# A change to a kernel

A Trainium2 kernel in raw Bass. Each change is traced through the code before it is run; then its result is given, and at the end why.

## The inputs

From the reference program:

~~~python
kernel_name = 'mk_vit_tower_postln_d1_tok_img768_r4_80e2cc'
~~~

The reference program's inputs, by name, type and shape:

~~~text
x: float32 [32, 3, 96, 96]
L0_tok_W: float32 [192, 768]
L0_tok_b: float32 [192]
L0_attn_qv_w: float32 [192, 384]
L0_attn_k_w: float32 [192, 192]
L0_attn_proj_w: float32 [192, 192]
L0_attn_proj_b: float32 [192]
L0_attn_ln_g: float32 [192]
L0_attn_ln_b: float32 [192]
L0_attn_fc1_w: float32 [192, 48]
L0_attn_fc1_b: float32 [48]
L0_attn_fc2_w: float32 [48, 24]
L0_attn_fc2_b: float32 [24]
L0_ffn_ln1_g: float32 [192]
L0_ffn_ln1_b: float32 [192]
L0_ffn_qkv_w: float32 [192, 576]
L0_ffn_qkv_b: float32 [576]
L0_ffn_proj_w: float32 [192, 192]
L0_ffn_proj_b: float32 [192]
L0_ffn_ln2_g: float32 [192]
L0_ffn_ln2_b: float32 [192]
L0_ffn_gate_w: float32 [192, 8]
L0_ffn_w1: float32 [8, 192, 768]
L0_ffn_b1: float32 [8, 768]
L0_ffn_w2: float32 [8, 768, 192]
L0_ffn_b2: float32 [8, 192]
~~~

## The kernel

This version passes the check below. Parts that the changes do not touch are left out, as marked.

~~~python
from contextlib import ExitStack
import concourse.bass as bass
from concourse import mybir
ALU = mybir.AluOpType
ACT = mybir.ActivationFunctionType
F32 = mybir.dt.float32
F16 = mybir.dt.float16
BF16 = mybir.dt.bfloat16
AX_X = mybir.AxisListType.X
B, N, C = 32, 36, 192
NREF = 10
BM = B - NREF
HEADS, HD = 12, 16
JB = 3
T = JB * N
NT = -(-B // JB)
NTOK = NT * T
MT = -(-BM // JB)
KF = 6
HF = C // 2
E1, E2 = C // 4, C // 8
STEPS = 3
EXP, HID = 8, 768
HJ = HID // 128
EPS = 1e-5
SCALE = float(HD) ** -0.5
COS_EPS = 1e-8
FIRST_REF = BM * N - (MT - 1) * T
LAST = B * N - (NT - 1) * T
CHUNKS = [(0, 4), (4, 4), (8, 3)]
P = 128
ET = B * N // P
EC = 3
NC = ET // EC
PASSES = ((0, 0), (0, 1), (1, 0))
PIECES = 3 + 3 * EXP
BAR = 2.0 ** 15
V_TOKB, V_APB, V_ALG, V_ALB, V_FPB = range(5)
G_DIFF, G_LN1, G_LN2 = range(3)
def vit_kernel(nc, d, out):
    with ExitStack() as ctx:
        def sb(name, shape, dt=F32):
            return ctx.enter_context(nc.sbuf_tensor(name, shape, dt))
        def sem(name):
            return ctx.enter_context(nc.semaphore(name))
        bank = [ctx.enter_context(nc.psum_tensor(f"bank{i}", [128, 512], F32)) for i in range(8)]
# ... lines 47 to 62 left out
        wvp = sb("wvph", [HF, 2, 2, C], F16), sb("wvpl", [HF, 2, 2, C], BF16)
# ... lines 64 to 69 left out
        ident = sb("ident", [P, P])
# ... lines 71 to 85 left out
        mask = sb("mask", [T, MT])
        mask2 = sb("mask2", [T, MT])
        gbd = sb("gbd", [HF, 2, HF])
        xs_all = sb("xs", [P, NT, C])
        xs = xs_all[0:T]
# ... lines 91 to 101 left out
        yb = sb("yb", [T, 2, C])
# ... lines 103 to 107 left out
        rstd1 = sb("rstd1", [T, 4])
        fbias = sb("fbias", [T, C])
        h1 = xs
        hb = sb("hb", [T, 2, C])
        x1 = sb("x1", [T, 2, C])
        def at(place, n, rows, dt=F32):
            v = spare[0:rows, place:place + (n if dt == F32 else n // 2)]
            return v if dt == F32 else v.bitcast(dt)
        x1T = at(4680, 2 * T, HF).rearrange("p (f t) -> p f t", f=2)
        x1Th = at(4896, 4 * T, HF, F16).rearrange("p (b f t) -> p b f t", b=2, f=2)
        x1Tl = at(5112, 4 * T, HF, BF16).rearrange("p (b f t) -> p b f t", b=2, f=2)
        aoTh = at(5328, 2 * T, HF, F16).rearrange("p (f t) -> p f t", f=2)
        aoTl = at(5436, 2 * T, HF, BF16).rearrange("p (f t) -> p f t", f=2)
        qkT = at(2592, 6 * T, 128).rearrange("p (a g t) -> p a g t", a=2, g=3)
        qkh = at(3240, 6 * T, 128, F16).rearrange("p (a g t) -> p a g t", a=2, g=3)
        qkl = at(3564, 6 * T, 128, BF16).rearrange("p (a g t) -> p a g t", a=2, g=3)
        v2h = at(3888, 2 * HEADS * (HD + 1), T, F16).rearrange("p (b u d) -> p b u d", b=2, u=HEADS)
        v2l = at(4092, 2 * HEADS * (HD + 1), T, BF16).rearrange("p (b u d) -> p b u d", b=2, u=HEADS)
        s_max = sb("s_max", [T, HEADS])
        prob = spare[0:T, 0:HEADS * T].rearrange("p (u m) -> p u m", u=HEADS)
        nmax = sb("nmax", [T, HEADS])
        prec = sb("prec", [T, HEADS])
        pTh = at(1296, HEADS * T, T, F16).rearrange("p (u m) -> p u m", u=HEADS)
        pTl = at(1944, HEADS * T, T, BF16).rearrange("p (u m) -> p u m", u=HEADS)
        ao = spare[0:T, 4296:4680].rearrange("p (b c) -> p b c", b=2)
        base = sb("base", [T, 2, C])
        xn = sb("xn", [T, 2, C])
        xnT = hT
# ... lines 136 to 145 left out
        NH = 4
# ... lines 147 to 150 left out
        res_dram = nc.dram_tensor("res_dram", [NTOK, C], F32, kind="Internal").ap()
        SCR = MT
        scratch = nc.dram_tensor("scratch", [SCR, JB * HEADS * N * HD], F32, kind="Internal").ap()
# ... lines 154 to 162 left out
        S = {}
        for name in ("tok_psum h_ready hT_psum hT_ready e1_psum e1_ready ex_psum sq_ready nrm_ready "
                     "exn_ready rb_psum cos_ready th_ready k_psum k_ready g_psum g_ready wqg_psum wqg_ready "
                     "xs_ready xT_psum xT_ready qT_psum qv_psum qp_ready vm_ready qTm_ready r_psum rm_ready o_psum "
# ... lines 167 to 174 left out
        NI = STEPS * MT
        def weights(q, low):
            if q < 2:
                return wqk[low][:, q].rearrange("p k c -> p (k c)"), stage[0:HF, q % 2, 0:4 * C]
            if q == 2:
                return wvp[low][:].rearrange("p a k c -> p (a k c)"), stage[0:HF, q % 2, 0:4 * C]
            e, k = (q - 3) // 3, q % 3
            if k < 2:
                return (w1h, w1l)[low][:, e, k, :], stage[0:HF, q % 2, 0:HID]
            return (w2h, w2l)[low][:, e].rearrange("p j c -> p (j c)"), stage[:, q % 2, :]
        EARLY = ["vecs", "fc1", "fc1b", "fc2", "fc2b", "ident", "sel", "rowm", "kw", "wqT", "bdm"]
        DIFF = ["wq", "wqv", "colm", "wpa", "gains"]
        FFN = ["vbb", "qkbm", "gate", "b1", "b2", "iota8"]
# ... lines 188 to 239 left out
        def _(pe):
            def mm(o, l, r, start=True, stop=True):
                return nc.tensor.matmul(o, l, r, start=start, stop=stop)
            def turn(o, i):
                for f in range(2):
                    last = nc.tensor.transpose(o[:, f, :], i[:, f * HF:(f + 1) * HF], ident[0:T, 0:T])
                return last
            def halves(b):
                return bank[b][0:HF, 0:2 * T].rearrange("p (f t) -> p f t", f=2)
            halves2 = bank[0][0:HF, 2 * T:4 * T].rearrange("p (f t) -> p f t", f=2)
            def split_mm(o, left, right):
                n = len(left) * len(PASSES)
                for m, (k, (a, b)) in enumerate((k, ab) for k in range(len(left)) for ab in PASSES):
                    last = mm(o, left[k][a], right[k][b], m == 0, m == n - 1)
                return last
# ... lines 255 to 348 left out
            def to_columns(t):
                pe.wait_ge(S["x1_ready"], t + 1)
                turn(halves(0), x1[:, t % 2]).then_inc(S["x1T_psum"], 1)
# ... lines 352 to 356 left out
            split_mm(bank[7][0:T, 0:C], [(vbh[:, k], vbl[:, k]) for k in range(2)],
                     [(wvp[0][:, 1, k], wvp[1][:, 1, k]) for k in range(2)]).then_inc(S["fb_psum"], 1)
            to_columns(0)
            for i in range(NT + 4):
                if 0 <= i - 3 < NT:
                    t = i - 3
                    pe.wait_ge(S["aoT_ready"], t + 1)
                    pe.wait_ge(S["ao_ready"], min(t + 2, NT))
                    pe.wait_ge(S["fb_ready"], 1)
                    if t >= 1:
                        pe.wait_ge(S["res_ready"], t)
                    pe.wait_ge(S["aol_ready"], t + 1)
                    split_mm(bank[7][0:T, 0:C], [(aoTh[:, k], aoTl[:, k]) for k in range(2)],
                             [(wvp[0][:, 1, k], wvp[1][:, 1, k]) for k in range(2)]).then_inc(S["pr_psum"], 1)
                if i >= 5:
                    pe.wait_ge(S["xnT_ready"], i - 4)
                if i < NT:
                    t = i
                    pe.wait_ge(S["x1h_ready"], t + 1)
                    pe.wait_ge(S["x1l_ready"], t + 1)
                    if t >= 2:
                        pe.wait_ge(S["pTl_ready"], 4 * (t - 1))
                    x = [(x1Th[:, t % 2, k], x1Tl[:, t % 2, k]) for k in range(2)]
                    for a in range(2):
                        for g in range(3):
# ... lines 382 to 384 left out
                    split_mm(bank[0][0:T, 0:C], x, [(wvp[0][:, 0, k], wvp[1][:, 0, k]) for k in range(2)]).then_inc(S["v_psum"], 1)
                if 1 <= i <= NT:
                    t = i - 1
                    pe.wait_ge(S["p_exp"], 4 * (t + 1))
                    pe.wait_ge(S["qk_ready"], 2 * min(i + 1, NT))
                    for r in range(4):
                        if r >= 2:
                            pe.wait_ge(S["pTl_ready"], 4 * t + r - 1)
                        for g in range(3):
                            last = nc.tensor.transpose(bank[5 + r % 2][0:T, g * T:(g + 1) * T], prob[:, 3 * r + g, :], ident[0:T, 0:T])
                        last.then_inc(S["pT_psum"], 1)
                if i < NT:
                    pe.wait_ge(S["vl_ready"], i + 1)
                if i + 1 < NT:
                    to_columns(i + 1)
                if 0 <= i - 2 < NT:
                    t = i - 2
                    pe.wait_ge(S["ao_ready"], t + 1)
                    turn(halves2, ao[:, t % 2]).then_inc(S["aoT_psum"], 1)
                if i < NT:
                    pe.wait_ge(S["qkh_ready"], 2 * (i + 1))
                    pe.wait_ge(S["qkl_ready"], 2 * (i + 1))
                    if i >= 1:
                        pe.wait_ge(S["p_exp"], 4 * i)
                    for g in range(3):
                        for r in range(4):
                            rows = slice(32 * r, 32 * r + 32)
                            last = split_mm(bank[1 + r][0:T, g * T:(g + 1) * T], [(qkh[rows, 0, g], qkl[rows, 0, g])],
                                            [(qkh[rows, 1, g], qkl[rows, 1, g])])
                    last.then_inc(S["s_psum"], 1)
                if 0 <= i - 4 < NT:
                    t = i - 4
                    pe.wait_ge(S["xn_ready"], t + 1)
                    pe.wait_ge(S["x1T_ready"], min(i + 2, NT))
                    pe.wait_ge(S["aol_ready"], min(i - 1, NT))
                    turn(halves(0), xn[:, t % 2]).then_inc(S["xnT_psum"], 1)
                if 1 <= i <= NT:
                    t = i - 1
                    pe.wait_ge(S["pTl_ready"], 4 * (t + 1))
                    if t >= 2:
                        pe.wait_ge(S["res_ready"], t - 1)
                    for hh in range(HEADS):
                        last = split_mm(bank[7][0:T, hh * (HD + 1):(hh + 1) * (HD + 1)], [(pTh[:, hh], pTl[:, hh])],
                                        [(v2h[:, t % 2, hh], v2l[:, t % 2, hh])])
                    last.then_inc(S["ao_psum"], 1)
            pe.wait_ge(S["xnT_ready"], NT)
            for t in range(ET):
                for k in range(2):
                    last = mm(bank[0][:, t * EXP:(t + 1) * EXP], xnT[:, k, t * P:(t + 1) * P], gate[:, k, :], k == 0, k == 1)
            last.then_inc(S["lg_psum"], 1)
            def first(i):
                e, c = i // NC, i % NC
                cols = slice(c * EC * P, (c + 1) * EC * P)
                for j in range(HJ):
                    m = i * HJ + j
                    if m >= 4:
                        pe.wait_ge(S["hid_ready"], m - 3)
                    for n, (k, (a, b)) in enumerate((k, ab) for k in range(2) for ab in PASSES):
                        last = mm(bank[2 + m % 4][:, 0:EC * P], (w1h, w1l)[a][:, e, k, j * P:(j + 1) * P], (xnh, xnl)[b][:, k, cols],
                                  n == 0, n == 5)
                    last.then_inc(S["hid_psum"], 1)
# ... lines 446 to 479 left out
        def _(act):
            def copy(o, i):
                return nc.scalar.activation(o, i, ACT.Copy)
            def halves(b):
                return bank[b][0:HF, 0:2 * T].rearrange("p (f t) -> p f t", f=2)
# ... lines 485 to 502 left out
            def affine(o, i, which):
                for f in range(2):
                    last = nc.scalar.activation(o[:, f], i[:, f], ACT.Identity, scale=gains[:, which, 0, f:f + 1], bias=gains[:, which, 1, f:f + 1])
                return last
            for i in range(PIECES + 3):
                if i < NI:
                    act.wait_ge(S["xT_psum"], i + 1)
                    if i >= 2:
                        act.wait_ge(S["qv_psum"], i - 1)
                    if i < MT:
                        last = copy(xTs[:, i % 2], halves(0))
# ... lines 514 to 543 left out
            def columns(t):
                act.wait_ge(S["x1T_psum"], t + 1)
                if t >= 1:
                    act.wait_ge(S["x1l_ready"], t)
                affine(x1T, halves(0), G_LN1).then_inc(S["x1T_ready"], 1)
                act.wait_ge(S["x1T_ready"], t + 1)
                copy(x1Th[:, t % 2], x1T).then_inc(S["x1h_ready"], 1)
            columns(0)
            for i in range(NT + 4):
                if i < NT:
                    act.wait_ge(S["v_psum"], i + 1)
                    if i >= 2:
                        act.wait_ge(S["ao_psum"], i - 1)
                    copy(v2h[:, i % 2, :, 0:HD], bank[0][0:T, 0:C].rearrange("p (u d) -> p u d", u=HEADS)).then_inc(S["v_ready"], 1)
                    for a in range(2):
                        act.wait_ge(S["qk_ready"], 2 * i + a + 1)
                        if i >= 1 and a == 0:
                            act.wait_ge(S["s_psum"], i)
                        copy(qkh[:, a], qkT[:, a]).then_inc(S["qkh_ready"], 1)
                if 1 <= i <= NT:
                    t = i - 1
                    if t >= 1:
                        act.wait_ge(S["ao_psum"], t)
                    for r in range(4):
                        act.wait_ge(S["pT_psum"], 4 * t + r + 1)
                        copy(pTh[:, 3 * r:3 * r + 3, :].rearrange("p a b -> p (a b)"), bank[5 + r % 2][0:T, 0:3 * T]).then_inc(S["pTh_ready"], 1)
                if 0 <= i - 2 < NT:
                    act.wait_ge(S["aoT_psum"], i - 1)
                if i + 1 < NT:
                    columns(i + 1)
                if 0 <= i - 2 < NT:
                    if i >= 3:
                        act.wait_ge(S["pr_psum"], i - 2)
                    copy(aoTh, halves2).then_inc(S["aoT_ready"], 1)
                if i < NT:
                    if i >= 1:
                        act.wait_ge(S["pT_psum"], 4 * i)
                    for r in range(4):
                        act.wait_ge(S["nmax_ready"], 4 * i + r + 1)
                        for g in range(3):
                            hh = 3 * r + g
                            last = nc.scalar.activation(prob[:, hh, :], bank[1 + r][0:T, g * T:(g + 1) * T], ACT.Exp,
                                                        scale=SCALE, bias=nmax[:, hh:hh + 1])
                        last.then_inc(S["p_exp"], 1)
                if 0 <= i - 4 < NT:
                    t = i - 4
                    act.wait_ge(S["xnT_psum"], t + 1)
                    affine(xnT[:, :, t * T:(t + 1) * T], halves(0), G_LN2).then_inc(S["xnT_ready"], 1)
            def hidden(i0, i1):
                for i in range(i0, i1):
                    e = i // NC
                    for j in range(HJ):
                        m = i * HJ + j
                        act.wait_ge(S["hid_psum"], m + 1)
                        if m >= NH:
                            act.wait_ge(S["hidl_ready"], m - NH + 1)
                        nc.scalar.activation(hidf[:, m % NH], bank[2 + m % 4][:, 0:EC * P], ACT.Gelu, bias=b1[:, e, j:j + 1]).then_inc(S["hid_ready"], 1)
# ... lines 601 to 609 left out
        def _(dve):
            V = nc.vector
# ... lines 612 to 614 left out
            def link(ins):
                chain[0] += 1
                ins.then_inc(S["dve_chain"], 1)
                dve.wait_ge(S["dve_chain"], chain[0])
            def vec(v):
                return vecs[:, v, :]
            def moments(x):
                if n_ln[0]:
                    dve.wait_ge(S["var_ready"], n_ln[0])
                link(V.bn_stats(stats[0:x.shape[0]], x))
                n_ln[0] += 1
                V.bn_aggr(mv[0:x.shape[0], (n_ln[0] - 1) % 4], stats[0:x.shape[0]]).then_inc(S["var_ready"], 1)
                return n_ln[0] - 1
            def centred(o, x, n, r=rstd):
                rows = x.shape[0]
                return V.tensor_scalar(o, x, mv[0:rows, n % 4, 0:1], r[0:rows, n % 4:n % 4 + 1], ALU.subtract, ALU.mult)
# ... lines 631 to 659 left out
                V.tensor_scalar(xs[:, t], h[:, t], mask[:, t:t + 1], None, ALU.mult).then_inc(S["xs_ready"], 1)
# ... lines 661 to 699 left out
            dve.wait_ge(S["fb_psum"], 1)
            V.tensor_tensor(fbias[:], bank[7][0:T, 0:C], vec(V_FPB), ALU.add).then_inc(S["fb_ready"], 1)
            dve.wait_ge(ffn_in, 16 * len(FFN))
            first = {}
            def combine(t):
                if t < MT:
                    link(V.tensor_scalar(xs[:, t], xs[:, t], mask[:, t:t + 1], None, ALU.mult))
                    link(V.scalar_tensor_tensor(out=xs[:, t], in0=h[:, t], scalar=mask2[:, t:t + 1], in1=xs[:, t], op0=ALU.mult, op1=ALU.add))
                else:
                    link(V.tensor_scalar(xs[:, t], h[:, t], 2.0, None, ALU.mult))
                first[t] = moments(xs[:, t])
            def normalise(t):
                dve.wait_ge(S["std_ready"], first[t] + 1)
                if t >= 2:
                    dve.wait_ge(S["x1T_psum"], t - 1)
                centred(x1[:, t % 2], xs[:, t], first[t], rstd1).then_inc(S["x1_ready"], 1)
                centred(h1[:, t], xs[:, t], first[t]).then_inc(S["h1_ready"], 1)
            def high(t):
                cols = slice(t * T, (t + 1) * T)
                dve.wait_ge(S["xnT_ready"], t + 1)
                V.tensor_copy(xnh[:, :, cols], xnT[:, :, cols]).then_inc(S["xnh_ready"], 1)
            def columns_low(t):
                dve.wait_ge(S["x1h_ready"], t + 1)
                V.tensor_tensor(x1Tl[:, t % 2], x1T, x1Th[:, t % 2], ALU.subtract).then_inc(S["x1l_ready"], 1)
# ... lines 724 to 729 left out
            for i in range(NT + 3):
                second = None
                if i >= 3:
                    t = i - 3
                    dve.wait_ge(S["pr_psum"], t + 1)
                    dve.wait_ge(S["hb_ready"], t + 1)
                    V.tensor_tensor(yb[:, t % 2], bank[7][0:T, 0:C], hb[:, t % 2], ALU.add).then_inc(S["res_ready"], 1)
                    dve.wait_ge(S["res_ready"], t + 1)
                    if t >= 2:
                        dve.wait_ge(S["base_ready"], t - 1)
                    second = moments(yb[:, t % 2])
                if i < NT:
                    for a in range(2):
                        dve.wait_ge(S["qk_psum"], 2 * i + a + 1)
                        if i >= 1 and a == 0:
                            dve.wait_ge(S["qkh_ready"], 2 * i)
                            dve.wait_ge(S["qkl_ready"], 2 * i)
                        V.tensor_tensor(qkT[:, a].rearrange("p g t -> p (g t)"), bank[5 + a][:, 0:3 * T],
                                        qkbm[:, a].rearrange("p g t -> p (g t)"), ALU.add).then_inc(S["qk_ready"], 1)
                if i < NT:
                    dve.wait_ge(S["v_ready"], i + 1)
                    V.tensor_tensor(v2l[:, i % 2, :, 0:HD], bank[0][0:T, 0:C].rearrange("p (u d) -> p u d", u=HEADS),
                                    v2h[:, i % 2, :, 0:HD], ALU.subtract).then_inc(S["vl_ready"], 1)
                if 1 <= i <= NT:
                    t = i - 1
                    for r in range(4):
                        dve.wait_ge(S["pTh_ready"], 4 * t + r + 1)
                        hs = slice(3 * r, 3 * r + 3)
                        V.tensor_tensor(pTl[:, hs].rearrange("p a b -> p (a b)"), bank[5 + r % 2][0:T, 0:3 * T],
                                        pTh[:, hs].rearrange("p a b -> p (a b)"), ALU.subtract).then_inc(S["pTl_ready"], 1)
                if i + 1 < NT:
                    columns_low(i + 1)
                if 0 <= i - 2 < NT:
                    t = i - 2
                    dve.wait_ge(S["aoT_ready"], t + 1)
                    V.tensor_tensor(aoTl, halves2, aoTh, ALU.subtract).then_inc(S["aol_ready"], 1)
                if i + 2 < NT:
                    normalise(i + 2)
                if i >= 3:
                    t = i - 3
                    dve.wait_ge(S["std_ready"], second + 1)
                    if t >= 2:
                        dve.wait_ge(S["xnT_psum"], t - 1)
                    centred(xn[:, t % 2], yb[:, t % 2], second).then_inc(S["xn_ready"], 1)
                if i < NT:
                    dve.wait_ge(S["s_psum"], i + 1)
                    for r in range(4):
                        hs = slice(3 * r, 3 * r + 3)
                        link(V.tensor_reduce(s_max[:, hs], bank[1 + r][0:T, 0:3 * T].rearrange("p (u m) -> p u m", u=3), AX_X, ALU.max))
                        V.tensor_scalar(nmax[:, hs], s_max[:, hs], -SCALE, None, ALU.mult).then_inc(S["nmax_ready"], 1)
                if 1 <= i <= NT:
                    t = i - 1
                    dve.wait_ge(S["ao_psum"], t + 1)
                    if t >= 2:
                        dve.wait_ge(S["aoT_psum"], t - 1)
                    heads = bank[7][0:T, 0:HEADS * (HD + 1)].rearrange("p (u d) -> p u d", u=HEADS)
                    link(V.reciprocal(prec[:], heads[:, :, HD]))
                    V.tensor_tensor(ao[:, t % 2].rearrange("p (u d) -> p u d", u=HEADS), heads[:, :, 0:HD],
                                    prec[:, :, None].broadcast_to([T, HEADS, HD]), ALU.mult).then_inc(S["ao_ready"], 1)
                if i + 3 < NT:
                    combine(i + 3)
                if 0 <= i - 5 < NT:
                    high(i - 5)
            for t in range(NT - 2, NT):
                high(t)
            dve.wait_ge(S["lg_psum"], 1)
            link(V.tensor_copy(lg[:], bank[0][:, 0:ET * EXP].rearrange("p (t e) -> p t e", t=ET)))
            def wide(v):
                return v[:, :, None].broadcast_to([P, ET, EXP])
            def rows8(k):
                return iota8[:, k:k + 1, :].broadcast_to([P, ET, EXP])
# ... lines 801 to 818 left out
            def split(i):
                for j in range(HJ):
                    m = i * HJ + j
                    dve.wait_ge(S["hid_ready"], m + 1)
                    if i >= 2 and j == 0:
                        dve.wait_ge(S["ye_psum"], EC * (i - 1))
                    V.tensor_copy(hidh[:, i % 2, j], hidf[:, m % NH]).then_inc(S["hidh_ready"], 1)
                    dve.wait_ge(S["hidh_ready"], m + 1)
                    V.tensor_tensor(hidl[:, i % 2, j], hidf[:, m % NH], hidh[:, i % 2, j], ALU.subtract).then_inc(S["hidl_ready"], 1)
# ... lines 828 to 855 left out
        def _(pool):
            G = nc.gpsimd
            chain, n_ln = [0], [0]
            def link(ins):
                chain[0] += 1
                ins.then_inc(S["pool_chain"], 1)
                pool.wait_ge(S["pool_chain"], chain[0])
            def root(twice=False, rows=T):
                n = n_ln[0]
                k = slice(n % 4, n % 4 + 1)
                n_ln[0] += 1
                var = mv[0:rows, n % 4, 1:2]
                pool.wait_ge(S["var_ready"], n + 1)
                ve = veps[0:rows]
                link(G.tensor_scalar(ve, var, EPS, None, ALU.add))
                last = G.tensor_tensor(rstd[0:rows, k], ve, nhalf[0:rows], ALU.pow)
                if twice:
                    link(last)
                    link(G.tensor_tensor(ve, var, rstd[0:rows, k], ALU.mult))
                    link(G.tensor_tensor(ve, ve, rstd[0:rows, k], ALU.mult))
                    link(G.tensor_scalar(ve, ve, EPS, None, ALU.add))
                    link(G.tensor_tensor(ve, ve, nhalf[0:rows], ALU.pow))
                    last = G.tensor_tensor(rstd1[:, k], ve, rstd[0:rows, k], ALU.mult)
                last.then_inc(S["std_ready"], 1)
                pool.wait_ge(S["std_ready"], n + 1)
# ... lines 881 to 889 left out
            for t in range(3):
                root(twice=True)
            def low(t):
                cols = slice(t * T, (t + 1) * T)
                pool.wait_ge(S["xnh_ready"], t + 1)
                G.tensor_tensor(xnl[:, :, cols], xnT[:, :, cols], xnh[:, :, cols], ALU.subtract).then_inc(S["xnl_ready"], 1)
            for i in range(NT + 3):
                if 0 <= i - 3 < NT:
                    root()
                    t = i - 3
                    pool.wait_ge(S["res_ready"], t + 1)
                    if t >= 2:
                        pool.wait_ge(base_stored[t % 2], 16 * (t // 2))
                    G.tensor_tensor(base[:, t % 2], yb[:, t % 2], h1[:, t], ALU.add).then_inc(S["base_ready"], 1)
                if i < NT:
                    for a in range(2):
                        pool.wait_ge(S["qkh_ready"], 2 * i + a + 1)
                        if i >= 1 and a == 0:
                            pool.wait_ge(S["s_psum"], i)
                        G.tensor_tensor(qkl[:, a], qkT[:, a], qkh[:, a], ALU.subtract).then_inc(S["qkl_ready"], 1)
                if i + 3 < NT:
                    root(twice=True)
                if 0 <= i - 5 < NT:
                    low(i - 5)
                if 0 <= i - 2 < NT:
                    t = i - 2
                    pool.wait_ge(S["h1_ready"], t + 1)
                    pool.wait_ge(S["fb_ready"], 1)
                    if t >= 2:
                        pool.wait_ge(S["res_ready"], t - 1)
                    G.tensor_tensor(hb[:, t % 2], h1[:, t], fbias[:], ALU.add).then_inc(S["hb_ready"], 1)
            for t in range(NT - 2, NT):
                low(t)
            for t in range(ET):
                root(rows=P)
def kernel(**inputs):
# ... lines 926 to 929 left out
    def halves(w):
        return w.reshape(2, HF, -1).transpose(1, 0, 2)
# ... lines 932 to 977 left out
    for name, v in data.items():
        v = np.ascontiguousarray(v, dtype=np.float32)
        arrays["in_" + name] = v
        aps[name] = nc.dram_tensor("in_" + name, v.shape, F32, kind="ExternalInput").ap()
    out = nc.dram_tensor("out", (B, N, C), F32, kind="ExternalOutput").ap()
# ... lines 983 to 986 left out
~~~

## The check

Each version is built for the chip and then run in the instruction-level simulator with its race detector on. The run must end, and the outputs must be finite and agree with the reference within bounds. A version can fail by a data race, a semaphore race, a deadlock, NaN or inf, wrong values, a read of memory that it has not written, or a refusal by the build. The simulator fills memory that was never written with NaN and refuses most reads of bytes that still belong to an earlier tile. The race detector takes semaphore waits and drains, with what follows from them, as order. Queue order serves between TensorE's matmuls and transposes, except in the row-tile case below; on another engine it does not order a compute instruction's write after an earlier compute instruction's read, whatever the distance. It also counts as data races, when nothing orders them, two engines on one PSUM bank and 32-partition quadrant, reads included; two matmuls from different row tiles of one tiling mode into one bank and quadrant; and two Pool instructions in which different Q7 cores both read or both write the same 16 partitions, the cores being counted from each operand's start partition. A wait on an engine's compute instruction covers its earlier compute instructions. Most reads of SBUF or PSUM bytes last written under another tensor's name are refused, padding included.

## Change 1, to the kernel above

~~~diff
--- before.py
+++ after.py
@@ -127,8 +127,8 @@
         prob = spare[0:T, 0:HEADS * T].rearrange("p (u m) -> p u m", u=HEADS)
         nmax = sb("nmax", [T, HEADS])
         prec = sb("prec", [T, HEADS])
-        pTh = at(1296, HEADS * T, T, F16).rearrange("p (u m) -> p u m", u=HEADS)
-        pTl = at(1944, HEADS * T, T, BF16).rearrange("p (u m) -> p u m", u=HEADS)
+        pTh = at(1296, 2 * HEADS * T, T, F16).rearrange("p (b u m) -> p b u m", b=2, u=HEADS)
+        pTl = at(5544, 2 * HEADS * T, T, BF16).rearrange("p (b u m) -> p b u m", b=2, u=HEADS)
         ao = spare[0:T, 4296:4680].rearrange("p (b c) -> p b c", b=2)
         base = sb("base", [T, 2, C])
         xn = sb("xn", [T, 2, C])
@@ -163,7 +163,7 @@
         S = {}
         for name in ("tok_psum h_ready hT_psum hT_ready e1_psum e1_ready ex_psum sq_ready nrm_ready "
                      "exn_ready rb_psum cos_ready th_ready k_psum k_ready g_psum g_ready wqg_psum wqg_ready "
-                     "xs_ready xT_psum xT_ready qT_psum qv_psum qp_ready vm_ready qTm_ready r_psum rm_ready o_psum "
+                     "xs_ready hm_ready xT_psum xT_ready qT_psum qv_psum qp_ready vm_ready qTm_ready r_psum rm_ready o_psum "
                      "o_ready ocT_psum ocT_ready y_psum y_read var_ready std_ready pool_chain "
                      "fb_psum fb_ready ones_ready x1_ready h1_ready x1T_psum x1T_ready x1h_ready qk_psum qk_ready v_psum v_ready vl_ready qkh_ready qkl_ready x1l_ready aol_ready vbh_ready "
                      "s_psum nmax_ready p_exp pT_psum pTh_ready pTl_ready ao_psum ao_ready aoT_psum aoT_ready pr_psum "
@@ -358,75 +358,75 @@
                      [(wvp[0][:, 1, k], wvp[1][:, 1, k]) for k in range(2)]).then_inc(S["fb_psum"], 1)
             to_columns(0)
             for i in range(NT + 4):
-                if 0 <= i - 3 < NT:
-                    t = i - 3
-                    pe.wait_ge(S["aoT_ready"], t + 1)
-                    pe.wait_ge(S["ao_ready"], min(t + 2, NT))
-                    pe.wait_ge(S["fb_ready"], 1)
-                    if t >= 1:
-                        pe.wait_ge(S["res_ready"], t)
-                    pe.wait_ge(S["aol_ready"], t + 1)
-                    split_mm(bank[7][0:T, 0:C], [(aoTh[:, k], aoTl[:, k]) for k in range(2)],
-                             [(wvp[0][:, 1, k], wvp[1][:, 1, k]) for k in range(2)]).then_inc(S["pr_psum"], 1)
-                if i >= 5:
-                    pe.wait_ge(S["xnT_ready"], i - 4)
                 if i < NT:
-                    t = i
-                    pe.wait_ge(S["x1h_ready"], t + 1)
-                    pe.wait_ge(S["x1l_ready"], t + 1)
-                    if t >= 2:
-                        pe.wait_ge(S["pTl_ready"], 4 * (t - 1))
-                    x = [(x1Th[:, t % 2, k], x1Tl[:, t % 2, k]) for k in range(2)]
+                    pe.wait_ge(S["x1h_ready"], i + 1)
+                    pe.wait_ge(S["x1l_ready"], i + 1)
+                    if i >= 1:
+                        pe.wait_ge(S["qk_ready"], 2 * i)
+                    x = [(x1Th[:, i % 2, k], x1Tl[:, i % 2, k]) for k in range(2)]
                     for a in range(2):
+                        if a == 1 and i >= 4:
+                            pe.wait_ge(S["res_ready"], i - 3)
                         for g in range(3):
                             cols = slice(g * 128, (g + 1) * 128)
                             last = split_mm(bank[5 + a][:, g * T:(g + 1) * T], [(wqk[0][:, a, k, cols], wqk[1][:, a, k, cols]) for k in range(2)], x)
                         last.then_inc(S["qk_psum"], 1)
-                    split_mm(bank[0][0:T, 0:C], x, [(wvp[0][:, 0, k], wvp[1][:, 0, k]) for k in range(2)]).then_inc(S["v_psum"], 1)
+                if i >= 1:
+                    pe.wait_ge(S["vl_ready"], min(i, NT))
+                if i >= 5:
+                    pe.wait_ge(S["xnT_ready"], i - 4)
+                if i + 1 < NT:
+                    to_columns(i + 1)
+                if 0 <= i - 3 < NT:
+                    t = i - 3
+                    pe.wait_ge(S["ao_ready"], t + 1)
+                    turn(halves2, ao[:, t % 2]).then_inc(S["aoT_psum"], 1)
                 if 1 <= i <= NT:
                     t = i - 1
-                    pe.wait_ge(S["p_exp"], 4 * (t + 1))
-                    pe.wait_ge(S["qk_ready"], 2 * min(i + 1, NT))
                     for r in range(4):
-                        if r >= 2:
-                            pe.wait_ge(S["pTl_ready"], 4 * t + r - 1)
+                        pe.wait_ge(S["p_exp"], 4 * t + r + 1)
                         for g in range(3):
-                            last = nc.tensor.transpose(bank[5 + r % 2][0:T, g * T:(g + 1) * T], prob[:, 3 * r + g, :], ident[0:T, 0:T])
+                            last = nc.tensor.transpose(bank[1 + r][0:T, g * T:(g + 1) * T], prob[:, 3 * r + g, :], ident[0:T, 0:T])
                         last.then_inc(S["pT_psum"], 1)
-                if i < NT:
-                    pe.wait_ge(S["vl_ready"], i + 1)
-                if i + 1 < NT:
-                    to_columns(i + 1)
                 if 0 <= i - 2 < NT:
                     t = i - 2
-                    pe.wait_ge(S["ao_ready"], t + 1)
-                    turn(halves2, ao[:, t % 2]).then_inc(S["aoT_psum"], 1)
+                    pe.wait_ge(S["pTl_ready"], 4 * (t + 1))
+                    pe.wait_ge(S["fb_ready"], 1)
+                    if t >= 1:
+                        pe.wait_ge(S["ao_ready"], t)
+                    for hh in range(HEADS):
+                        last = split_mm(bank[7][0:T, hh * (HD + 1):(hh + 1) * (HD + 1)], [(pTh[:, t % 2, hh], pTl[:, t % 2, hh])],
+                                        [(v2h[:, t % 2, hh], v2l[:, t % 2, hh])])
+                    last.then_inc(S["ao_psum"], 1)
+                pe.wait_ge(S["x1T_ready"], min(i + 2, NT))
+                if i >= 3:
+                    pe.wait_ge(S["aol_ready"], min(i - 2, NT))
+                if i < NT:
+                    split_mm(bank[0][0:T, 0:C], x, [(wvp[0][:, 0, k], wvp[1][:, 0, k]) for k in range(2)]).then_inc(S["v_psum"], 1)
+                if 0 <= i - 4 < NT:
+                    t = i - 4
+                    pe.wait_ge(S["xn_ready"], t + 1)
+                    turn(halves2, xn[:, t % 2]).then_inc(S["xnT_psum"], 1)
+                if 0 <= i - 3 < NT:
+                    t = i - 3
+                    pe.wait_ge(S["aoT_ready"], t + 1)
+                    pe.wait_ge(S["aol_ready"], t + 1)
+                    pe.wait_ge(S["qk_ready"], 2 * min(i + 1, NT))
+                    if t >= 1:
+                        pe.wait_ge(S["res_ready"], t)
+                    split_mm(bank[6][0:T, 0:C], [(aoTh[:, k], aoTl[:, k]) for k in range(2)],
+                             [(wvp[0][:, 1, k], wvp[1][:, 1, k]) for k in range(2)]).then_inc(S["pr_psum"], 1)
                 if i < NT:
                     pe.wait_ge(S["qkh_ready"], 2 * (i + 1))
                     pe.wait_ge(S["qkl_ready"], 2 * (i + 1))
                     if i >= 1:
-                        pe.wait_ge(S["p_exp"], 4 * i)
+                        pe.wait_ge(S["pTl_ready"], 4 * i)
                     for g in range(3):
                         for r in range(4):
                             rows = slice(32 * r, 32 * r + 32)
                             last = split_mm(bank[1 + r][0:T, g * T:(g + 1) * T], [(qkh[rows, 0, g], qkl[rows, 0, g])],
                                             [(qkh[rows, 1, g], qkl[rows, 1, g])])
                     last.then_inc(S["s_psum"], 1)
-                if 0 <= i - 4 < NT:
-                    t = i - 4
-                    pe.wait_ge(S["xn_ready"], t + 1)
-                    pe.wait_ge(S["x1T_ready"], min(i + 2, NT))
-                    pe.wait_ge(S["aol_ready"], min(i - 1, NT))
-                    turn(halves(0), xn[:, t % 2]).then_inc(S["xnT_psum"], 1)
-                if 1 <= i <= NT:
-                    t = i - 1
-                    pe.wait_ge(S["pTl_ready"], 4 * (t + 1))
-                    if t >= 2:
-                        pe.wait_ge(S["res_ready"], t - 1)
-                    for hh in range(HEADS):
-                        last = split_mm(bank[7][0:T, hh * (HD + 1):(hh + 1) * (HD + 1)], [(pTh[:, hh], pTl[:, hh])],
-                                        [(v2h[:, t % 2, hh], v2l[:, t % 2, hh])])
-                    last.then_inc(S["ao_psum"], 1)
             pe.wait_ge(S["xnT_ready"], NT)
             for t in range(ET):
                 for k in range(2):
@@ -505,6 +505,10 @@
                     last = nc.scalar.activation(o[:, f], i[:, f], ACT.Identity, scale=gains[:, which, 0, f:f + 1], bias=gains[:, which, 1, f:f + 1])
                 return last
             for i in range(PIECES + 3):
+                if i < NT:
+                    if i < MT:
+                        act.wait_ge(S["xs_ready"], i + 1)
+                    nc.scalar.activation(h[:, i], h[:, i], ACT.Copy, scale=mask2[:, i:i + 1] if i < MT else 2.0).then_inc(S["hm_ready"], 1)
                 if i < NI:
                     act.wait_ge(S["xT_psum"], i + 1)
                     if i >= 2:
@@ -547,14 +551,31 @@
                     act.wait_ge(S["x1l_ready"], t)
                 affine(x1T, halves(0), G_LN1).then_inc(S["x1T_ready"], 1)
                 act.wait_ge(S["x1T_ready"], t + 1)
+                if t >= 2:
+                    act.wait_ge(S["v_psum"], t - 1)
                 copy(x1Th[:, t % 2], x1T).then_inc(S["x1h_ready"], 1)
             columns(0)
             for i in range(NT + 4):
+                if 1 <= i <= NT:
+                    t = i - 1
+                    if t >= 1:
+                        act.wait_ge(S["pT_psum"], 4 * t)
+                    for r in range(4):
+                        act.wait_ge(S["nmax_ready"], 4 * t + r + 1)
+                        for g in range(3):
+                            hh = 3 * r + g
+                            last = nc.scalar.activation(prob[:, hh, :], bank[1 + r][0:T, g * T:(g + 1) * T], ACT.Exp,
+                                                        scale=SCALE, bias=nmax[:, hh:hh + 1])
+                        last.then_inc(S["p_exp"], 1)
+                if 0 <= i - 3 < NT:
+                    act.wait_ge(S["aoT_psum"], i - 2)
+                if i + 1 < NT:
+                    columns(i + 1)
+                if 0 <= i - 3 < NT:
+                    if i >= 4:
+                        act.wait_ge(S["pr_psum"], i - 3)
+                    copy(aoTh, halves2).then_inc(S["aoT_ready"], 1)
                 if i < NT:
-                    act.wait_ge(S["v_psum"], i + 1)
-                    if i >= 2:
-                        act.wait_ge(S["ao_psum"], i - 1)
-                    copy(v2h[:, i % 2, :, 0:HD], bank[0][0:T, 0:C].rearrange("p (u d) -> p u d", u=HEADS)).then_inc(S["v_ready"], 1)
                     for a in range(2):
                         act.wait_ge(S["qk_ready"], 2 * i + a + 1)
                         if i >= 1 and a == 0:
@@ -562,33 +583,21 @@
                         copy(qkh[:, a], qkT[:, a]).then_inc(S["qkh_ready"], 1)
                 if 1 <= i <= NT:
                     t = i - 1
-                    if t >= 1:
-                        act.wait_ge(S["ao_psum"], t)
+                    if t >= 2:
+                        act.wait_ge(S["ao_psum"], t - 1)
                     for r in range(4):
                         act.wait_ge(S["pT_psum"], 4 * t + r + 1)
-                        copy(pTh[:, 3 * r:3 * r + 3, :].rearrange("p a b -> p (a b)"), bank[5 + r % 2][0:T, 0:3 * T]).then_inc(S["pTh_ready"], 1)
-                if 0 <= i - 2 < NT:
-                    act.wait_ge(S["aoT_psum"], i - 1)
-                if i + 1 < NT:
-                    columns(i + 1)
-                if 0 <= i - 2 < NT:
-                    if i >= 3:
-                        act.wait_ge(S["pr_psum"], i - 2)
-                    copy(aoTh, halves2).then_inc(S["aoT_ready"], 1)
+                        copy(pTh[:, t % 2, 3 * r:3 * r + 3, :].rearrange("p a b -> p (a b)"), bank[1 + r][0:T, 0:3 * T]).then_inc(S["pTh_ready"], 1)
+                if 0 <= i - 4 < NT:
+                    act.wait_ge(S["xnT_psum"], i - 3)
                 if i < NT:
-                    if i >= 1:
-                        act.wait_ge(S["pT_psum"], 4 * i)
-                    for r in range(4):
-                        act.wait_ge(S["nmax_ready"], 4 * i + r + 1)
-                        for g in range(3):
-                            hh = 3 * r + g
-                            last = nc.scalar.activation(prob[:, hh, :], bank[1 + r][0:T, g * T:(g + 1) * T], ACT.Exp,
-                                                        scale=SCALE, bias=nmax[:, hh:hh + 1])
-                        last.then_inc(S["p_exp"], 1)
+                    act.wait_ge(S["v_psum"], i + 1)
+                    if i >= 2:
+                        act.wait_ge(S["ao_psum"], i - 1)
+                    copy(v2h[:, i % 2, :, 0:HD], bank[0][0:T, 0:C].rearrange("p (u d) -> p u d", u=HEADS)).then_inc(S["v_ready"], 1)
                 if 0 <= i - 4 < NT:
                     t = i - 4
-                    act.wait_ge(S["xnT_psum"], t + 1)
-                    affine(xnT[:, :, t * T:(t + 1) * T], halves(0), G_LN2).then_inc(S["xnT_ready"], 1)
+                    affine(xnT[:, :, t * T:(t + 1) * T], halves2, G_LN2).then_inc(S["xnT_ready"], 1)
             def hidden(i0, i1):
                 for i in range(i0, i1):
                     e = i // NC
@@ -702,18 +711,17 @@
             dve.wait_ge(ffn_in, 16 * len(FFN))
             first = {}
             def combine(t):
+                dve.wait_ge(S["hm_ready"], t + 1)
                 if t < MT:
-                    link(V.tensor_scalar(xs[:, t], xs[:, t], mask[:, t:t + 1], None, ALU.mult))
-                    link(V.scalar_tensor_tensor(out=xs[:, t], in0=h[:, t], scalar=mask2[:, t:t + 1], in1=xs[:, t], op0=ALU.mult, op1=ALU.add))
-                else:
-                    link(V.tensor_scalar(xs[:, t], h[:, t], 2.0, None, ALU.mult))
-                first[t] = moments(xs[:, t])
+                    link(V.scalar_tensor_tensor(out=xs[:, t], in0=xs[:, t], scalar=mask[:, t:t + 1], in1=h[:, t], op0=ALU.mult, op1=ALU.add))
+                first[t] = moments((xs if t < MT else h)[:, t])
             def normalise(t):
                 dve.wait_ge(S["std_ready"], first[t] + 1)
                 if t >= 2:
                     dve.wait_ge(S["x1T_psum"], t - 1)
-                centred(x1[:, t % 2], xs[:, t], first[t], rstd1).then_inc(S["x1_ready"], 1)
-                centred(h1[:, t], xs[:, t], first[t]).then_inc(S["h1_ready"], 1)
+                src = (xs if t < MT else h)[:, t]
+                centred(x1[:, t % 2], src, first[t], rstd1).then_inc(S["x1_ready"], 1)
+                centred(h1[:, t], src, first[t]).then_inc(S["h1_ready"], 1)
             def high(t):
                 cols = slice(t * T, (t + 1) * T)
                 dve.wait_ge(S["xnT_ready"], t + 1)
@@ -727,17 +735,14 @@
             combine(1)
             normalise(1)
             combine(2)
-            for i in range(NT + 3):
-                second = None
-                if i >= 3:
-                    t = i - 3
-                    dve.wait_ge(S["pr_psum"], t + 1)
-                    dve.wait_ge(S["hb_ready"], t + 1)
-                    V.tensor_tensor(yb[:, t % 2], bank[7][0:T, 0:C], hb[:, t % 2], ALU.add).then_inc(S["res_ready"], 1)
-                    dve.wait_ge(S["res_ready"], t + 1)
-                    if t >= 2:
-                        dve.wait_ge(S["base_ready"], t - 1)
-                    second = moments(yb[:, t % 2])
+            for i in range(NT + 4):
+                if 1 <= i <= NT:
+                    t = i - 1
+                    dve.wait_ge(S["s_psum"], t + 1)
+                    for r in range(4):
+                        hs = slice(3 * r, 3 * r + 3)
+                        link(V.tensor_reduce(s_max[:, hs], bank[1 + r][0:T, 0:3 * T].rearrange("p (u m) -> p u m", u=3), AX_X, ALU.max))
+                        V.tensor_scalar(nmax[:, hs], s_max[:, hs], -SCALE, None, ALU.mult).then_inc(S["nmax_ready"], 1)
                 if i < NT:
                     for a in range(2):
                         dve.wait_ge(S["qk_psum"], 2 * i + a + 1)
@@ -746,39 +751,21 @@
                             dve.wait_ge(S["qkl_ready"], 2 * i)
                         V.tensor_tensor(qkT[:, a].rearrange("p g t -> p (g t)"), bank[5 + a][:, 0:3 * T],
                                         qkbm[:, a].rearrange("p g t -> p (g t)"), ALU.add).then_inc(S["qk_ready"], 1)
-                if i < NT:
-                    dve.wait_ge(S["v_ready"], i + 1)
-                    V.tensor_tensor(v2l[:, i % 2, :, 0:HD], bank[0][0:T, 0:C].rearrange("p (u d) -> p u d", u=HEADS),
-                                    v2h[:, i % 2, :, 0:HD], ALU.subtract).then_inc(S["vl_ready"], 1)
+                if i + 1 < NT:
+                    columns_low(i + 1)
+                if 0 <= i - 3 < NT:
+                    t = i - 3
+                    dve.wait_ge(S["aoT_ready"], t + 1)
+                    V.tensor_tensor(aoTl, halves2, aoTh, ALU.subtract).then_inc(S["aol_ready"], 1)
                 if 1 <= i <= NT:
                     t = i - 1
                     for r in range(4):
                         dve.wait_ge(S["pTh_ready"], 4 * t + r + 1)
                         hs = slice(3 * r, 3 * r + 3)
-                        V.tensor_tensor(pTl[:, hs].rearrange("p a b -> p (a b)"), bank[5 + r % 2][0:T, 0:3 * T],
-                                        pTh[:, hs].rearrange("p a b -> p (a b)"), ALU.subtract).then_inc(S["pTl_ready"], 1)
-                if i + 1 < NT:
-                    columns_low(i + 1)
+                        V.tensor_tensor(pTl[:, t % 2, hs].rearrange("p a b -> p (a b)"), bank[1 + r][0:T, 0:3 * T],
+                                        pTh[:, t % 2, hs].rearrange("p a b -> p (a b)"), ALU.subtract).then_inc(S["pTl_ready"], 1)
                 if 0 <= i - 2 < NT:
                     t = i - 2
-                    dve.wait_ge(S["aoT_ready"], t + 1)
-                    V.tensor_tensor(aoTl, halves2, aoTh, ALU.subtract).then_inc(S["aol_ready"], 1)
-                if i + 2 < NT:
-                    normalise(i + 2)
-                if i >= 3:
-                    t = i - 3
-                    dve.wait_ge(S["std_ready"], second + 1)
-                    if t >= 2:
-                        dve.wait_ge(S["xnT_psum"], t - 1)
-                    centred(xn[:, t % 2], yb[:, t % 2], second).then_inc(S["xn_ready"], 1)
-                if i < NT:
-                    dve.wait_ge(S["s_psum"], i + 1)
-                    for r in range(4):
-                        hs = slice(3 * r, 3 * r + 3)
-                        link(V.tensor_reduce(s_max[:, hs], bank[1 + r][0:T, 0:3 * T].rearrange("p (u m) -> p u m", u=3), AX_X, ALU.max))
-                        V.tensor_scalar(nmax[:, hs], s_max[:, hs], -SCALE, None, ALU.mult).then_inc(S["nmax_ready"], 1)
-                if 1 <= i <= NT:
-                    t = i - 1
                     dve.wait_ge(S["ao_psum"], t + 1)
                     if t >= 2:
                         dve.wait_ge(S["aoT_psum"], t - 1)
@@ -786,12 +773,32 @@
                     link(V.reciprocal(prec[:], heads[:, :, HD]))
                     V.tensor_tensor(ao[:, t % 2].rearrange("p (u d) -> p u d", u=HEADS), heads[:, :, 0:HD],
                                     prec[:, :, None].broadcast_to([T, HEADS, HD]), ALU.mult).then_inc(S["ao_ready"], 1)
+                if i < NT:
+                    dve.wait_ge(S["v_ready"], i + 1)
+                    V.tensor_tensor(v2l[:, i % 2, :, 0:HD], bank[0][0:T, 0:C].rearrange("p (u d) -> p u d", u=HEADS),
+                                    v2h[:, i % 2, :, 0:HD], ALU.subtract).then_inc(S["vl_ready"], 1)
+                second = None
+                if 0 <= i - 3 < NT:
+                    t = i - 3
+                    dve.wait_ge(S["pr_psum"], t + 1)
+                    dve.wait_ge(S["hb_ready"], t + 1)
+                    V.tensor_tensor(yb[:, t % 2], bank[6][0:T, 0:C], hb[:, t % 2], ALU.add).then_inc(S["res_ready"], 1)
+                    dve.wait_ge(S["res_ready"], t + 1)
+                    if t >= 2:
+                        dve.wait_ge(S["base_ready"], t - 1)
+                    second = moments(yb[:, t % 2])
+                if i + 2 < NT:
+                    normalise(i + 2)
                 if i + 3 < NT:
                     combine(i + 3)
-                if 0 <= i - 5 < NT:
-                    high(i - 5)
-            for t in range(NT - 2, NT):
-                high(t)
+                if 0 <= i - 4 < NT:
+                    high(i - 4)
+                if second is not None:
+                    t = i - 3
+                    dve.wait_ge(S["std_ready"], second + 1)
+                    if t >= 2:
+                        dve.wait_ge(S["xnT_psum"], t - 1)
+                    centred(xn[:, t % 2], yb[:, t % 2], second).then_inc(S["xn_ready"], 1)
             dve.wait_ge(S["lg_psum"], 1)
             link(V.tensor_copy(lg[:], bank[0][:, 0:ET * EXP].rearrange("p (t e) -> p t e", t=ET)))
             def wide(v):
@@ -893,7 +900,20 @@
                 cols = slice(t * T, (t + 1) * T)
                 pool.wait_ge(S["xnh_ready"], t + 1)
                 G.tensor_tensor(xnl[:, :, cols], xnT[:, :, cols], xnh[:, :, cols], ALU.subtract).then_inc(S["xnl_ready"], 1)
-            for i in range(NT + 3):
+            for i in range(NT + 4):
+                if i < NT:
+                    for a in range(2):
+                        pool.wait_ge(S["qkh_ready"], 2 * i + a + 1)
+                        if i >= 1 and a == 0:
+                            pool.wait_ge(S["s_psum"], i)
+                        G.tensor_tensor(qkl[:, a], qkT[:, a], qkh[:, a], ALU.subtract).then_inc(S["qkl_ready"], 1)
+                if 0 <= i - 2 < NT:
+                    t = i - 2
+                    pool.wait_ge(S["h1_ready"], t + 1)
+                    pool.wait_ge(S["fb_ready"], 1)
+                    if t >= 2:
+                        pool.wait_ge(S["res_ready"], t - 1)
+                    G.tensor_tensor(hb[:, t % 2], h1[:, t], fbias[:], ALU.add).then_inc(S["hb_ready"], 1)
                 if 0 <= i - 3 < NT:
                     root()
                     t = i - 3
@@ -901,25 +921,10 @@
                     if t >= 2:
                         pool.wait_ge(base_stored[t % 2], 16 * (t // 2))
                     G.tensor_tensor(base[:, t % 2], yb[:, t % 2], h1[:, t], ALU.add).then_inc(S["base_ready"], 1)
-                if i < NT:
-                    for a in range(2):
-                        pool.wait_ge(S["qkh_ready"], 2 * i + a + 1)
-                        if i >= 1 and a == 0:
-                            pool.wait_ge(S["s_psum"], i)
-                        G.tensor_tensor(qkl[:, a], qkT[:, a], qkh[:, a], ALU.subtract).then_inc(S["qkl_ready"], 1)
                 if i + 3 < NT:
                     root(twice=True)
-                if 0 <= i - 5 < NT:
-                    low(i - 5)
-                if 0 <= i - 2 < NT:
-                    t = i - 2
-                    pool.wait_ge(S["h1_ready"], t + 1)
-                    pool.wait_ge(S["fb_ready"], 1)
-                    if t >= 2:
-                        pool.wait_ge(S["res_ready"], t - 1)
-                    G.tensor_tensor(hb[:, t % 2], h1[:, t], fbias[:], ALU.add).then_inc(S["hb_ready"], 1)
-            for t in range(NT - 2, NT):
-                low(t)
+                if 0 <= i - 4 < NT:
+                    low(i - 4)
             for t in range(ET):
                 root(rows=P)
 def kernel(**inputs):
~~~

### Trace

1. The hunks, in order.
 - `pTh`, `pTl` gain a parity axis: words 1296 to 2592 and 5544 to 6840 of `spare`.
 - Semaphore `hm_ready` is added.
 - The PE attention loop is reordered. Transposed probabilities go to banks 1-4, `pr` to bank 6, `xn` columns to `halves2` of bank 0, and `ao` is a trip later.
 - ACT scales `h[:, i]` in place in the earlier loop.
 - ACT `columns` gains a `v_psum` wait. Its attention loop is reordered, with the `v2h` copy late and the `xnT` affine directly after it.
 - DVE `combine` and `normalise` read the scaled `h`, and the DVE loop is reordered to NT + 4 trips.
 - The Pool loop is reordered: `qkl`, `hb`, `base`, then the `root` call and `low`.

2. Space. T = 108, so 2·12·108 = 2592 half-words = 1296 words. `pTh` ends at 2592, where `qkT` begins. `pTl` starts at 5544, where `aoTl` ends (5436 + 108), and ends at 6840. The width of `spare` is in left-out lines, so no total can be formed.

3. Scaled `h`. ACT waits `xs_ready` i + 1 for i < 8, which covers DVE's printed read of `h[:, i]`. For tiles 8-10 that wait has already reached 8. DVE waits `hm_ready` t + 1 before reading. xs·mask + h·mask2 keeps its value, and tiles 8-10 still get 2h. The writer of `mask2` and other early readers of `h` are left out. For t ≥ 8, `h1` is `xs[:, t]`, written whole by `centred` before Pool reads it under `h1_ready`.

4. Deadlock, first trips.
 - i = 0: PE issues QK(0), then `to_columns(1)` (x1_ready 2, from `normalise(1)`). ACT `columns(1)` gives x1T_ready 2, PE issues v(0), and s(0) follows qkh/qkl = 2.
 - i = 1: DVE takes s_psum 1 and gives nmax. ACT exponentiates, PE transposes into banks 1-4, ACT and DVE split them, and s(1) waits pTl_ready 4.
 - i = 2: AO(0) waits pTl_ready 4; DVE's `ao` comes before its v2l step, and PE's v(2) waits for nothing later.
 - i = 3: `ao` 0 is turned on ao_ready 1; `pr` 0 waits aoT, aol = 1 and qk_ready 8.
 - i = 4: QK's second half waits res_ready 1, given by DVE in trip 3; `xn` 0 waits xn_ready 1, given at the end of that trip.
 - Last, i = 14: only `xn` 10 remains, with waits x1T_ready 11 and aol_ready 11. No cycle appears.

5. Banks 1-4. Does `pT` overwrite scores still being read? PE waits p_exp 4t + r + 1 per bank; ACT's exp waited nmax, after DVE's reduce. The next s waits pTl_ready 4i, and DVE's pTl follows ACT's pTh_ready. Every pair is ordered.

6. Banks 5-7. QK(i) waits qk_ready 2i; its half in bank 6 also waits res_ready i - 3, which is `pr` i - 4. `pr` waits qk_ready 2·min(i + 1, 11). In bank 7, AO(t) waits fb_ready and ao_ready t. All three are guarded.

7. Double buffers. `pTh` parity: ACT waits ao_psum t - 1, and DVE's pTl inherits it through pTh_ready. `v2h`: ACT waits ao_psum i - 1. x1Th: ACT waits v_psum t - 1, and x1Tl follows x1h_ready. `yb[t % 2]` against Pool's `base` of t - 2: hb_ready t + 1 comes from Pool trip t + 2 and that `base` from trip t + 1, so it is covered. Moments run second then first on DVE; Pool's roots have the same order.

8. Bank 0, first half of a trip. `to_columns(i + 1)` follows vl_ready i and xnT_ready i - 4. Can ACT's affine x1T run while PE turns `ao` into `halves2`? ACT first has `act.wait_ge(S["aoT_psum"], i - 2)`, so no. DVE's aoTl follows aoT_ready, later than that affine. PE's v(i) waits x1T_ready i + 2 and aol_ready i - 2, so all these readers are done.

9. Bank 0, second half. PE issues v(i) to columns 0:192, then `turn(halves2, xn[:, t % 2])`. ACT must not read v while PE turns `xn`: it waits xnT_psum i - 3 before the v copy, which closes that pair.

10. Next on ACT: `copy(v2h[:, i % 2, :, 0:HD], bank[0][0:T, 0:C]...).then_inc(S["v_ready"], 1)`, followed with no wait by `affine(xnT[:, :, t * T:(t + 1) * T], halves2, G_LN2)`. DVE: `dve.wait_ge(S["v_ready"], i + 1)`, then `V.tensor_tensor(v2l[:, i % 2, :, 0:HD], bank[0][0:T, 0:C]...)`. Is there an order between the affine and this subtract?

11. At i = 4 (t = 0), v_ready 5 releases DVE into bank 0, partitions 0-107. ACT's next instructions read bank 0, partitions 0-95, columns 216-431. ACT never waits `vl_ready`. Before the subtract DVE waits v_ready 5, ao_psum 3 and the like, none of them after the affine; `high(0)`, which waits xnT_ready 1, comes later on DVE. PE's wait on vl_ready 5 stands in trip 5, after xnT_psum 1 was already given. So neither read precedes the other by any semaphore.

12. In the old code PE waited `vl_ready` i + 1 before `to_columns(i + 1)` and before the `xn` turn that released the affine; that wait moved to the following trip. The columns are disjoint, but the Trainium skill's PSUM page states that ScalarE and VectorE reading one bank and quadrant together raise `PSUM_COLLISION`, disjoint columns included. The pair recurs for i = 4 to 10.

13. Remaining places. At the tail, PE waits xnT_ready 11 before lg in bank 0, and that implies the `pr`, `ao` and aol reads. `prec` reuse has DVE links between successive trips. `ao[t % 2]` waits aoT_psum t - 1. Nothing further appears.

14. Weighing. The loop appears to progress, and values look kept. The unordered pair of bank 0 reads on ACT and DVE exists on every schedule from trip 4 and follows v_ready almost at once on both engines. The unseen width of `spare` and the writer of `mask2` are lesser doubts. The forecast is a data race by PSUM bank conflict.

Verdict before the run: it fails with a data race (chance of passing: 7 in 100).

### Result

The version failed with a data race.

~~~text
PsumBankConflict: PSUM bank conflict (core 0): DVE READ(bank0) and the earlier Activation READ(bank0) both use PSUM bank 0, partitions 0-31, and nothing orders them: the earlier instruction is Activation instruction #344 and engine DVE is only synchronized with Activation instructions through #342.
Prior Instruction I-6236 : ACT Activation out=[dt.float32@hT_set+1188:[[2376, 96], [1, 108]]] in=[dt.float32@bank0_set+324:[[512, 96], [1, 108]], dt.float32@gains_set+11:[[12, 96], [1, 1]], dt.float32@gains_set+9:[[12, 96], [1, 1]], 0] func=ActivationFunctionType.Identity  update:S[xnT_ready]++1
Current Instruction I-7767 : DVE TensorTensor wait:S[v_ready]>=5 out=[dt.bfloat16@xT_set+8184:[[14256, 108], [17, 12], [1, 16]]] in=[dt.float32@bank0_set:[[512, 108], [1, 192]], dt.float16@xT_set+7776:[[14256, 108], [17, 12], [1, 16]]] op=AluOpType.subtract  update:S[vl_ready]++1
~~~

## Trying a fix

Steps 10 to 12 found this fault. Activation #344 is the second half of the `affine` on `halves2` (+324 = 216 + 108); #342 is the `v2h` copy giving `v_ready` 5, all DVE's subtract waits for. The patch puts the affine before that copy.

~~~diff
--- before.py
+++ after.py
@@ -590,5 +590,7 @@
                         copy(pTh[:, t % 2, 3 * r:3 * r + 3, :].rearrange("p a b -> p (a b)"), bank[1 + r][0:T, 0:3 * T]).then_inc(S["pTh_ready"], 1)
                 if 0 <= i - 4 < NT:
-                    act.wait_ge(S["xnT_psum"], i - 3)
+                    t = i - 4
+                    act.wait_ge(S["xnT_psum"], t + 1)
+                    affine(xnT[:, :, t * T:(t + 1) * T], halves2, G_LN2).then_inc(S["xnT_ready"], 1)
                 if i < NT:
                     act.wait_ge(S["v_psum"], i + 1)
@@ -596,7 +598,4 @@
                         act.wait_ge(S["ao_psum"], i - 1)
                     copy(v2h[:, i % 2, :, 0:HD], bank[0][0:T, 0:C].rearrange("p (u d) -> p u d", u=HEADS)).then_inc(S["v_ready"], 1)
-                if 0 <= i - 4 < NT:
-                    t = i - 4
-                    affine(xnT[:, :, t * T:(t + 1) * T], halves2, G_LN2).then_inc(S["xnT_ready"], 1)
             def hidden(i0, i1):
                 for i in range(i0, i1):
~~~

With the affine first, `v_ready` i + 1 covers both its instructions, so DVE's bank 0 read follows them. Its own wait, `xnT_psum` i - 3, already stood there and follows v(i) and `aol_ready` on PE. No wait or count is added, so no cycle should arise, and trips 11 to 14 still run the affine. Steps 5 to 8 and 13 hold. Left-out users of `spare` and the later phase remain the doubt. Chance of passing: 87 in 100.

The patched version passed the check.

The run confirms that nothing else in the simulated program fails the check; the patched version was not run on a chip. The patch cures the fault: `v_ready` now comes after the affine, so DVE's subtract is really ordered behind it. It gives up the chance for that affine to overlap the subtract, and the `v2h` copy now stands behind the affine on ACT. The rest of change 1 stays, and the printed code shows no other place to mend.

## Why change 1 failed

The deciding rule is that two engines may not use one PSUM bank and quadrant unordered, reads and disjoint columns included. It comes from the check and the Trainium skill's PSUM page. That page measured ScalarE and VectorE reads colliding with wrong data and error 1004, so a run on a chip can return wrong data when the reads overlap.

The passing kernel had the same copy-then-affine order on ACT. There PE's wait on `vl_ready` i + 1 stood before the `xn` turn that released the affine.

The trace in hindsight. The forecast was right. Steps 10 and 11 decided it. Step 12 named the lost protection correctly, and its range i = 4 to 10 recounts: `xn` begins at i = 4 and v ends at i = 10.

Step 2 left the width of `spare` open. The message gives `xT_set` a row of 14256 two-byte elements, 7128 words, and places `v2h` at 7776 = 2·3888 in it, so that tensor is likely what `spare` views; `pTl` ends at 6840, inside it. Step 3 left open the writer of `mask2`, which lies in left-out lines. The patched version keeps those lines and passes, so the check settles both doubts for itself. The trace named no second fault, and the run showed none.

To carry over. When a loop reorder moves a PE wait such as the one on `vl_ready` past a turn into the same PSUM bank, check again every pair of accesses by two engines to one quadrant of that bank that the wait had ordered, two reads and disjoint columns included.
